# A change to a kernel

A Trainium2 kernel in raw Bass. Each change is traced through the code before it is run; then its result is given, and at the end why.

## The inputs

From the reference program:

~~~python
kernel_name = 'mk_cond_resid_d4_seqx_r8_9d1346'
~~~

The reference program's inputs, by name, type and shape:

~~~text
x: float32 [16, 128, 256]
cond_2048: float32 [16, 256]
L0_cond_W_emb: float32 [256, 512]
L0_cond_b_emb: float32 [512]
L0_cond_g_norm: float32 [256]
L0_cond_W_qkv: float32 [256, 768]
L0_cond_g_q: float32 [16]
L0_cond_g_k: float32 [16]
L0_cond_W_out: float32 [256, 256]
L1_cond_coupling: float32 [256, 256]
L1_cond_bias: float32 [256]
L2_cond_ada_w: float32 [256, 1536]
L2_cond_ada_b: float32 [1536]
L2_cond_qkv_w: float32 [256, 6144]
L2_cond_qkv_b: float32 [6144]
L2_cond_out_w: float32 [2048, 256]
L2_cond_out_b: float32 [256]
L2_cond_ffn_w1: float32 [256, 1024]
L2_cond_ffn_b1: float32 [1024]
L2_cond_ffn_w2: float32 [1024, 256]
L2_cond_ffn_b2: float32 [256]
L3_cond_W_ih: float32 [256, 768]
L3_cond_W_hh: float32 [256, 768]
L3_cond_b_ih: float32 [768]
L3_cond_b_hh: float32 [768]
~~~

## The kernel

This version passes the check below. Parts that the changes do not touch are left out, as marked.

~~~python
from contextlib import ExitStack
import numpy as np
import concourse.bass as bass
from concourse import mybir
F32 = mybir.dt.float32
F32R = mybir.dt.float32r
F16 = mybir.dt.float16
ACT = mybir.ActivationFunctionType
ALU = mybir.AluOpType
AX_X = mybir.AxisListType.X
MUL, ADD, SUB = ALU.mult, ALU.add, ALU.subtract
P = 128
B, T, D = 16, 128, 256
C = D // P
TOK = B * T
NB = TOK // 512
BB = B // NB
H0, D0 = 16, 16
H2, D2 = 16, 128
FF = 4 * D
DT, EPSILON, ALPHA, BETA, CLAMP = 0.01, 0.08, 0.7, 0.8, 20.0
# ... lines 22 to 25 left out
HS = 64.0
EARLY = 3
AHEAD = 3
# ... lines 29 to 34 stand in the diff
    def __init__(self, eng, sem):
        self.eng, self.sem, self.n = eng, sem, 0
    def __call__(self, ins):
        ins.then_inc(self.sem, 1)
        self.n += 1
        return self.n
    def wait(self, n):
        self.eng.wait_ge(self.sem, n)
def prepare(nc, ctx, a, g):
    sb = lambda name, shape, dt=F32: ctx.enter_context(nc.sbuf_tensor(name, shape, dt))
    sem = lambda name: ctx.enter_context(nc.semaphore(name))
    cond = sb("cond", [B, D])
    rows = sb("rows", [V_ROWS, P])
    x_tok = sb("x_tok", [P, B, D])
    xn_tok = sb("xn_tok", [P, B, D])
    square = sb("square", [P, 2, D])
# ... lines 51 to 53 left out
    w_emb = sb("w_emb", [P, C, 2 * D])
    coup = sb("coup", [P, C, D])
# ... lines 56 to 60 left out
    coup_n = sb("coup_n", [P, C * D])
    gain = sb("gain", [P, C, B])
    d_x = [sem(f"d_x{n}") for n in range(NB)]
# ... lines 64 to 67 left out
    act_chain = sem("act_chain")
    dve_chain = sem("dve_chain")
    rstd_ready = sem("rstd_ready")
# ... lines 71 to 77 stand in the diff
    with nc.Block() as block:
        @block.sync
        def _(sp):
            sp.dma_start(cond[:, :], a["cond_2048"]).then_inc(d_cond, 16)
            for n in range(NB):
                bs = slice(BB * n, BB * n + BB)
                sp.dma_start(x_tok[:, bs, :], x_in[:, bs, :]).then_inc(d_x[n], 16)
            by_chunk = lambda w: w.rearrange("(c p) n -> p c n", p=P)
            sp.dma_start(w_emb[:, :, :], by_chunk(a["L0_cond_W_emb"])).then_inc(d_emb, 16)
# ... lines 87 to 93 stand in the diff
            G = nc.gpsimd
            made(G.memset(g.ident[:, :], 0.0))
            made(G.memset(g.mean_w[:, :], 1.0 / D))
            n = made(G.memset(g.block_w[:, :], 1.0 / D0))
            made.wait(n)
# ... lines 99 to 103 left out
            made.wait(n)
# ... lines 105 to 107 left out
            made.wait(n)
            G.memset(ones_row[:, :], 1.0).then_inc(consts_made, 1)
        @block.scalar
        def _(act):
# ... lines 112 to 114 left out
            for v, w in ((V_GNORM, "L0_cond_g_norm"), (V_BEMB, "L0_cond_b_emb"),
                         (V_BIAS1, "L1_cond_bias"), (V_ADAB, "L2_cond_ada_b"),
# ... lines 117 to 124 left out
            chain = Count(act, act_chain)
            for b in range(B):
                act.wait_ge(d_x[b // BB], 16)
                if b >= 2:
                    chain.wait(b - 1)
                n = chain(A.activation(square[:, b % 2, :], x_tok[:, b, :], ACT.Square,
                                       accum_out=sum_sq[:, b:b + 1]))
            chain.wait(n)
            act.wait_ge(dve_chain, 1)
            n = chain(A.activation(log_ms[:, :], sum_sq[:, :], ACT.Ln, bias=g.eps6[:, :], scale=1.0 / D))
            chain.wait(n)
            A.activation(rstd[:, :], log_ms[:, :], ACT.Exp, scale=-0.5).then_inc(rstd_ready, 1)
            for n in range(2 * NB):
# ... lines 138 to 143 stand in the diff
            chain = Count(dve, dve_chain)
            chain(V.memset(g.eps6[:, :], EPS))
            dve.wait_ge(small_full, 1)
            V.tensor_copy(g.condT[:, :, :], bank[0][:, 0:W1]).then_inc(small_out, 1)
            dve.wait_ge(small_full, 2)
            V.tensor_copy(g.vec[:, :], bank[1][:, 0:V_ROWS]).then_inc(small_out, 1)
# ... lines 150 to 155 left out
            n = chain(V.tensor_scalar(g.coup_scale[:, 3:4], bank[0][:, 0:1], 1e-30, None, ALU.max))
            chain.wait(n)
            for i, step in enumerate((DT / 2, DT, DT / 6)):
                chain(V.tensor_scalar(g.coup_scale[:, i:i + 1], g.coup_scale[:, 3:4], step, None, MUL))
            n = chain(V.reciprocal(coup_inv[:, :], g.coup_scale[:, 3:4]))
            chain.wait(n)
            n = chain(V.tensor_scalar(coup_n[:, :], bank[2][:, :], coup_inv[:, 0:1], None, MUL))
            chain.wait(n)
            n = chain(V.tensor_copy(g.coup_hi[:, :], coup_n[:, :]))
            chain.wait(n)
            chain(V.tensor_tensor(g.coup_lo[:, :], coup_n[:, :], g.coup_hi[:, :], SUB))
            dve.wait_ge(small_full, 6)
            for m in range(2 * C):
                src = bank[1][:, B * m:B * m + B]
                bias = g.vec[:, V_BEMB + m:V_BEMB + m + 1]
                if m < C:
                    n = chain(V.tensor_scalar(gain[:, m, :], src, bias, 1.0, ADD, ADD))
                else:
# ... lines 174 to 194 stand in the diff
            pe.wait_ge(pool_made, 4)
            pe.wait_ge(d_cond, 16)
            for c in range(C):
                last = M.transpose(bank[0][:, B * c:B * c + B], cond[:, P * c:P * c + P], g.ident[0:B, 0:B])
            last.then_inc(small_full, 1)
            pe.wait_ge(d_rows, 16 * 13)
            M.transpose(bank[1][:, 0:V_ROWS], rows[:, :], g.ident[0:V_ROWS, 0:V_ROWS]).then_inc(small_full, 1)
            pe.wait_ge(d_coup, 16)
            for cm in range(C):
                for cn in range(C):
                    o = D * cm + P * cn
                    last = M.transpose(bank[2][:, o:o + P], coup[:, cn, P * cm:P * cm + P], g.ident[:, :])
            last.then_inc(small_full, 1)
            pe.wait_ge(small_out, 3)
            M.transpose(bank[3][0:1, 0:P], coup_abs[:, :], g.ident[:, :]).then_inc(small_full, 1)
            pe.wait_ge(small_out, 4)
            pe.wait_ge(consts_made, 1)
            M.matmul(bank[0][:, 0:1], ones_row[:, :], coup_top[:, :], start=True, stop=True).then_inc(small_full, 1)
            pe.wait_ge(d_emb, 16)
            for m in range(2 * C):
                for c in range(C):
                    last = M.matmul(bank[1][:, B * m:B * m + B], w_emb[:, c, P * m:P * m + P],
                                    g.condT[:, c, :], start=(c == 0), stop=(c == C - 1))
            last.then_inc(small_full, 1)
            def tiles(src, n, out, full):
                c = n // NB
                for i in range(BB):
                    last = M.transpose(out[:, P * i:P * i + P], src[:, BB * (n % NB) + i, P * c:P * c + P],
                                       g.ident[:, :])
                last.then_inc(full, 1)
            for n in range(2 * NB):
                pe.wait_ge(d_x[n % NB], 16)
                if n >= 2:
                    pe.wait_ge(x_out, n - 1)
                tiles(x_tok, n, bank[4 + n % 2], x_full)
# ... lines 230 to 236 stand in the diff
    sem = lambda name: ctx.enter_context(nc.semaphore(name))
    square = sb("square0", [P, 2, 512])
    rstd = [g.x1[:, :, :, :].rearrange("p t c b -> p (t c b)"), g.x2_flat[:, 0:C * TOK]]
# ... lines 240 to 247 left out
    units = [(w, m, n) for w in range(2) for m in range(C) for n in range(NB)]
    bank = g.bank
    def place(t, u):
        w, m, n = units[u]
        return t[:, m, 512 * n:512 * n + 512]
    xm = lambda c, n: g.xm[:, c, BB * n:BB * n + BB, :].rearrange("p b t -> p (b t)")
    with nc.Block() as block:
# ... lines 255 to 258 left out
        def _(pe):
            M = nc.tensor
            pe.wait_ge(g.d_w0, 32)
            def mean_square(u):
                pe.wait_ge(sq_ready, u + 1)
                if u >= 2:
                    pe.wait_ge(log_ready, u - 1)
                M.matmul(bank[4 + u % 2][:, :], g.block_w[:, :], square[:, u % 2, :], start=True,
                         stop=True).then_inc(ms_full, 1)
            for u, (w, m, n) in enumerate(units):
                if u >= 4:
                    pe.wait_ge(raw_out, u - 3)
                for c in range(C):
                    o = D * w + P * m
# ... lines 273 to 281 stand in the diff
                for k in range(2):
                    for c in range(C):
                        last = M.matmul(bank[6 + i % 2][:, D * k:D * k + D], g.xm[:, c, 2 * i + k, :],
                                        g.w_qkv0[:, c, 2 * D:3 * D], start=(c == 0), stop=(c == C - 1))
                last.then_inc(v_full, 1)
        @block.scalar
        def _(act):
            A = nc.scalar
            def logarithm(u):
                act.wait_ge(ms_full, u + 1)
                A.activation(rstd[u // 8][:, 512 * (u % 8):512 * (u % 8) + 512], bank[4 + u % 2][:, :], ACT.Ln,
                             bias=g.eps6[:, :]).then_inc(log_ready, 1)
            for w in range(2):
# ... lines 295 to 303 left out
                for i in range(2):
                    part = rstd[w][:, 2048 * i:2048 * i + 2048]
                    A.activation(part, part, ACT.Exp, scale=-0.5).then_inc(rstd_ready, 1)
# ... lines 307 to 315 left out
        def _(dve):
            V = nc.vector
            chain = Count(dve, dve_chain)
            heads = g.block_w[:, :].rearrange("p (h e) -> p h e", e=D0)
            n = chain(V.tensor_reduce(even[:, :], heads[:, ::2, 0], op=ADD, axis=AX_X))
            chain.wait(n)
            n = chain(V.tensor_scalar(even[:, :], even[:, :], float(D0), None, MUL))
            chain.wait(n)
            n = chain(V.tensor_scalar(odd[:, :], even[:, :], -1.0, 1.0, MUL, ADD))
            chain.wait(n)
            chain(V.tensor_scalar(gains[:, 0:1], g.vec[:, V_GQ:V_GQ + 1], D0 ** -0.5, None, MUL))
            chain(V.tensor_tensor(gains[:, 1:2], g.vec[:, V_GK:V_GK + 1], even[:, :], MUL))
            n = chain(V.tensor_tensor(gains[:, 2:3], g.vec[:, V_GK:V_GK + 1], odd[:, :], MUL))
            chain.wait(n)
            def normalise(dst, src, gain, u):
                dve.wait_ge(rstd_ready, u // 4 + 1)
                return V.scalar_tensor_tensor(place(dst, u), place(src, u), gains[:, gain:gain + 1],
# ... lines 333 to 345 left out
def attend0(nc, ctx, a, g):
    sb = lambda name, shape, dt=F32: ctx.enter_context(nc.sbuf_tensor(name, shape, dt))
    sem = lambda name: ctx.enter_context(nc.semaphore(name))
# ... lines 349 to 353 left out
    o0 = g.xm
    w_res = sb("w_res0", [P, C, D])
    s_full, max_ready, p_ready = sem("s_full"), sem("max_ready"), sem("p_ready")
# ... lines 357 to 363 stand in the diff
    with nc.Block() as block:
# ... lines 365 to 376 stand in the diff
                for i in range(4):
                    for u in (2 * w, 2 * w + 1):
                        b, r = divmod(u, 4)
                        rs = slice(32 * r, 32 * r + 32)
                        last = M.matmul(bank[u % 4][:, T * i:T * i + T], g.q0[rs, i // 2, T * b:T * b + T],
                                        g.k0[i % 2][rs, i // 2, T * b:T * b + T], start=True, stop=True)
                last.then_inc(s_full, 1)
            def turn(u):
# ... lines 385 to 387 left out
                for i in range(4):
                    last = M.transpose(bank[4 + u % 2][:, T * i:T * i + T], prob[:, u % 6, i, :], g.ident[:, :])
                last.then_inc(t_full, 1)
# ... lines 391 to 398 stand in the diff
                    m, e = divmod(i, 2)
                    for u in (2 * w, 2 * w + 1):
                        r = u % 4
                        last = M.matmul(bank[6 + b % 2][32 * r:32 * r + 32, T * m:T * m + T],
# ... lines 403 to 405 left out
            for w in range(U // 2 + 3):
                if w < U // 2:
                    scores(w)
                if 2 <= w < U // 2 + 2:
# ... lines 410 to 415 left out
            for i in range(C * NB):
                m, n = divmod(i, NB)
                if i >= 3:
                    pe.wait_ge(y_out, i - 2)
                for c in range(C):
                    last = M.matmul(bank[i % 3][:, :], w_res[:, c, P * m:P * m + P],
                                    o0[:, c, BB * n:BB * n + BB, :].rearrange("p b t -> p (b t)"),
# ... lines 423 to 425 left out
        def _(dve):
            V = nc.vector
            for c in range(C):
                ws = w_res[:, c, :]
                V.tensor_copy(ws, g.w_out0[:, c, :]).then_inc(w_copied, 1)
# ... lines 431 to 442 stand in the diff
                V.tensor_reduce(neg_max[:, u % 4, :], bank[u % 4][:, :].rearrange("p (h k) -> p h k", h=4),
                                op=ALU.max, axis=AX_X, negate=True).then_inc(max_ready, 1)
# ... lines 445 to 449 left out
            def inverse(u):
                dve.wait_ge(p_ready, u + 1)
                if u >= 4:
                    dve.wait_ge(pn_ready, u - 3)
                V.reciprocal(inv[:, u % 4, :], sums[:, u % 4, :]).then_inc(inv_ready, 1)
            for w in range(U // 2 + 2):
                if w < U // 2:
# ... lines 457 to 470 stand in the diff
                dve.wait_ge(y_full, i + 1)
                V.tensor_tensor(g.x1[:, :, m, bs].rearrange("p t b -> p b t"),
                                bank[i % 3][:, :].rearrange("p (b t) -> p b t", b=BB),
                                g.xT[:, m, bs, :], ADD).then_inc(y_out, 1)
        @block.scalar
        def _(act):
# ... lines 477 to 481 left out
            for u in range(U):
# ... lines 483 to 487 left out
                for i in range(4):
                    last = A.activation(prob[:, u % 6, i, :], bank[u % 4][:, T * i:T * i + T], ACT.Exp,
                                        bias=neg_max[:, u % 4, i:i + 1], accum_out=sums[:, u % 4, i:i + 1])
# ... lines 491 to 496 left out
            for m in range(C):
                act.wait_ge(y_out, NB * (m + 1))
                A.activation(g.drive[:, 0:T, m, :], g.x1[:, :, m, :], ACT.Identity,
                             bias=g.drive_b[:, m:m + 1], scale=DT / 2)
        @block.gpsimd
        def _(pool):
            G = nc.gpsimd
            G.tensor_scalar(g.drive_b[:, :], g.vec[:, V_BIAS1:V_BIAS1 + C], DT / 2,
                            -ALPHA / BETA * DT / 2, MUL, ADD).then_inc(bias_made, 1)
            for u in range(U):
                pool.wait_ge(inv_ready, u + 1)
                G.tensor_tensor(prob[:, u % 6, :, :], prob[:, u % 6, :, :],
# ... lines 509 to 514 stand in the diff
        for k in range(4):
            pe[r + 2 + 2 * k] = ("mean", n, k)
            pe[r + 20 + k] = ("var", n, k)
# ... lines 518 to 535 left out
    for n in range(EARLY):
        for at, item in [(15, ("square", n, 0)), (18, ("square", n, 1)), (25, ("log", n)), (26, ("rstd", n))] + [
                (28 + 2 * k + half, ("modulate", n, k, half)) for k in range(4) for half in range(2)] + [
                (37, ("high", n, 0)), (40, ("high", n, 1))]:
            i = ready(n) + at
# ... lines 541 to 549 left out
def store_tile(sp, g, n, i, src):
    if i % 12 < 8:
        src = src.rearrange("p (g x) -> p g x", g=NB)
    return sp.dma_start(tile_place(g, n, i), src)
def tile_products(nc, g, out, n, i, lo, hi, full):
    hg, k = divmod(i, 12)
    for m in range(lo, hi):
# ... lines 557 to 563 left out
        ins = nc.tensor.matmul(out, stat[w == 2], mov[w == 1], start=(m == 0), stop=(m == 5))
    if hi == 6:
        ins.then_inc(full, 1)
def tile_bias(g, i):
# ... lines 568 to 571 left out
    return g.vec[:, V_QKB + H2 + h:V_QKB + H2 + h + 1]
def scan1(nc, ctx, a, g):
    sb = lambda name, shape, dt=F32: ctx.enter_context(nc.sbuf_tensor(name, shape, dt))
    sem = lambda name: ctx.enter_context(nc.semaphore(name))
# ... lines 576 to 611 left out
        sem(n + "_1") for n in ("mod_ready", "modp_ready", "xh_ready", "xl_ready", "tile_full", "tile_out"))
    d_tile = [sem(f"d_tile{i}") for i in range(RING)]
    xc = sb("xc_1", [P, C, 512])
# ... lines 615 to 620 stand in the diff
    quarter = lambda k: slice(128 * k, 128 * k + 128)
    times = lambda n: slice(TB * n, TB * n + TB)
    f32 = lambda v: float(np.float32(v))
    Q_IN_S2, Q_IN_S3, Q_IN_S4 = f32(1.0 + h), f32(1.0 - h * e), f32(0.5 + h * k * e)
    S2_IN_Y, S3_IN_Y, S4_IN_Y = f32((1.0 + 2 * h * k * e) / 3), f32((2.0 - 2 * h * e) / 3), f32(2.0 / 3)
    want = (2.0 - 2 * h * k * k * e + 2 * h * k * e - 2 * h * e + 1.0) / 3
    Q_IN_Y = (want - S2_IN_Y * (1.0 + Q_IN_S2 - (1.0 + h)) - S3_IN_Y * (1.0 + Q_IN_S3 - (1.0 - h * e))
              - S4_IN_Y * (0.5 + Q_IN_S4 - (0.5 + h * k * e)))
# ... lines 629 to 634 stand in the diff
                if m >= C:
                    sp.wait_ge(wl_ready, 16 * (m - C + 1))
                sp.dma_start(w_raw[:, c, :], w[:, c, H2 * D2 * part:H2 * D2 * (part + 1)]).then_inc(d_w[c], 16)
            for u in range(g.tiles_out):
                sp.wait_ge(tile_out, u + 1)
                store_tile(sp, g, u // TILES, u % TILES, stage[:, u % RING, :]).then_inc(d_tile[u % RING], 16)
# ... lines 641 to 643 left out
        def _(dve):
            V = nc.vector
            STT = V.scalar_tensor_tensor
            cond = g.condT[:, :, :].rearrange("p c b -> p (c b)")
# ... lines 648 to 679 left out
            def piece(i):
                if W_AT + 4 <= i < W_AT + 100:
                    w_low(i - W_AT - 4)
                kind, *of = dve_at.get(i, (None,))
                if kind == "sum":
                    sums(*of)
                elif kind == "centre":
                    centre(*of)
                elif kind == "scaled":
                    scaled(*of)
                elif kind == "low":
                    x_low(*of)
            V.tensor_scalar(g.q_bias[:, :], g.vec[:, V_QKB:V_QKB + H2], D2 ** -0.5, None, MUL).then_inc(qb_made, 1)
            for j in range(T):
# ... lines 694 to 696 left out
                def do(ins):
                    ins.then_inc(dve_done, 1)
# ... lines 699 to 702 left out
                def low(stage):
                    dve.wait_ge(th_ready, 4 * j + stage)
                    V.tensor_tensor(th_lo[:, :], th_f, th_hi[:, :], SUB).then_inc(lo_ready, 1)
                def advance(stage, out, scale, n):
                    piece(4 * j + stage - 1)
                    dve.wait_ge(coupled_ready, 4 * j + stage)
                    after(n)
                    STT(out, coupled, g.coup_scale[:, scale:scale + 1], rest, MUL, ADD).then_inc(s_ready, 1)
                def stage_input(stage):
                    dve.wait_ge(s_ready, 4 * j + stage)
# ... lines 713 to 779 left out
        def _(pool):
            G = nc.gpsimd
            for j in range(T):
                if j:
                    pool.wait_ge(dve_done, ND * j - 1)
                else:
                    pool.wait_ge(init, 2)
# ... lines 787 to 792 stand in the diff
                        last = G.tensor_scalar(xc[:, 1, TB * b:TB * b + TB], xc[:, 1, TB * b:TB * b + TB],
                                               g.ada[:, C + 1, b:b + 1], g.ada[:, 1, b:b + 1], MUL, ADD)
                    last.then_inc(modp_ready, 1)
        @block.scalar
        def _(act):
# ... lines 798 to 806 left out
            def logarithm(n):
                act.wait_ge(var_full, 4 * n + 4)
                A.activation(rstd[:, :], VAR[:, :], ACT.Ln, bias=g.eps6[:, :]).then_inc(log_ready, 1)
            def root(n):
                act.wait_ge(log_ready, n + 1)
                A.activation(rstd[:, :], rstd[:, :], ACT.Exp, scale=-0.5).then_inc(rstd_ready, 1)
            def modulate(n, k, half):
                act.wait_ge(xhat_ready, 8 * n + C * k + 1)
                for b in (4 * k + 2 * half, 4 * k + 2 * half + 1):
                    last = A.activation(xc[:, 0, TB * b:TB * b + TB], xc[:, 0, TB * b:TB * b + TB], ACT.Identity,
                                        bias=g.ada[:, 0, b:b + 1], scale=g.ada[:, C, b:b + 1])
                last.then_inc(mod_ready, 1)
            def x_high(n, c):
                if c == 0:
                    act.wait_ge(mod_ready, 8 * n + 8)
                    if n:
                        act.wait_ge(tile_full, TILES * n)
# ... lines 824 to 829 stand in the diff
                if u >= RING:
                    act.wait_ge(d_tile[u % RING], 16 * (u // RING))
                out, src = stage[:, u % RING, :], TILE_BANK[u % 5][:, :]
                if i % 12 < 8:
                    A.activation(out, src, ACT.Identity, bias=tile_bias(g, i),
                                 scale=D2 ** -0.5 if i % 12 < 4 else 1.0).then_inc(tile_out, 1)
                else:
                    A.activation(out, src, ACT.Copy).then_inc(tile_out, 1)
            def piece(i):
                if W_AT <= i < W_AT + 96 and i % 4 == 0:
                    w_high((i - W_AT) // 4)
                kind, *of = act_at.get(i, (None,))
                if kind == "square":
                    squared(*of)
                elif kind == "log":
                    logarithm(*of)
                elif kind == "rstd":
                    root(*of)
                elif kind == "modulate":
                    modulate(*of)
                elif kind == "high":
# ... lines 851 to 856 stand in the diff
                for i, s in enumerate((y, s2, s3, s4_half)):
                    act.wait_ge(s_ready, 4 * j + i + 1)
                    scale = 2.0 if i == 3 else 1.0
                    A.activation(th_hi[:, :], s, ACT.Tanh, scale=scale).then_inc(hi_ready, 1)
                    A.activation(th_f, s, ACT.Tanh, scale=scale).then_inc(th_ready, 1)
                    piece(4 * j + i)
        @block.tensor
        def _(pe):
            def product(w, th, first, last):
                for c in range(C):
                    for m in range(C):
                        o = D * c + P * m
                        ins = nc.tensor.matmul(coupled[:, B * m:B * m + B], w[:, o:o + P],
                                               th[:, B * c:B * c + B], start=(first and c == 0 and m == 0),
                                               stop=(last and c == C - 1), skip_group_check=True)
                return ins
            def average(out, src, k, full):
                for c in range(C):
                    ins = nc.tensor.matmul(out[:, quarter(k)], g.mean_w[:, :], src(c), start=(c == 0), stop=(c == C - 1))
                ins.then_inc(full, 1)
# ... lines 877 to 885 left out
            def piece(i):
                kind, *of = pe_at.get(i, (None,))
                if kind == "mean":
                    n, k = of
                    pe.wait_ge(x2_ready, 8 * n + C * k + C)
                    average(MEAN, lambda c: g.x2[:, c, 4 * k:4 * k + 4, times(n)], k, mean_full)
                elif kind == "var":
                    n, k = of
                    pe.wait_ge(sq_ready, C * n + C)
# ... lines 895 to 900 stand in the diff
                product(g.coup_lo, th_hi, False, False)
                pe.wait_ge(lo_ready, i + 1)
                product(g.coup_hi, th_lo, False, True).then_inc(coupled_ready, 1)
                piece(i)
def load_unit(sp, g, u, what):
# ... lines 906 to 910 left out
    elif what == "k":
# ... lines 912 to 916 left out
def load_values(sp, g, u, n):
    hg, bg = divmod(u, 4)
    s = u % AHEAD
    values = g.v_dram[n, bg].rearrange("(b t) c -> t b c", b=BB)
    sp.dma_start(g.v2[s][TB * n:TB * n + TB, :, :], values[:, :, 512 * hg:512 * hg + 512]).then_inc(g.d_v[s], 16)
def finish_kv(nc, ctx, a, g):
    sb = lambda name, shape, dt=F32: ctx.enter_context(nc.sbuf_tensor(name, shape, dt))
    sem = lambda name: ctx.enter_context(nc.semaphore(name))
# ... lines 925 to 928 left out
    stage = sb("tile_stage_3", [P, RING, 512])
# ... lines 930 to 937 left out
    bank = g.bank
# ... lines 939 to 943 left out
    def modulate(eng, c, sem_done):
        for h in range(2):
            eng.wait_ge(xhat_ready, C * h + c + 1)
            for b in range(8 * h, 8 * h + 8):
                last = eng.tensor_scalar(xc[:, c, TB * b:TB * b + TB], xc[:, c, TB * b:TB * b + TB],
                                         g.ada[:, C + c, b:b + 1], g.ada[:, c, b:b + 1], MUL, ADD)
            last.then_inc(sem_done, 1)
            yield h
    def evacuate(eng, v, copy):
# ... lines 953 to 955 left out
        copy(stage[:, v % RING, :], bank[3 + v % 5][:, :], todo[v][1]).then_inc(tile_out[v % 2], 1)
    with nc.Block() as block:
        @block.sync
        def _(sp):
# ... lines 960 to 963 left out
            for v, (m, i) in enumerate(todo):
                sp.wait_ge(tile_out[v % 2], v // 2 + 1)
                store_tile(sp, g, m, i, stage[:, v % RING, :]).then_inc(d_tile[v % RING], 16)
# ... lines 967 to 978 left out
        def _(pe):
            M = nc.tensor
# ... lines 981 to 984 left out
            for h in range(2):
                pe.wait_ge(x2_ready, C * h + C)
                for c in range(C):
                    last = M.matmul(bank[1 + h][:, 0:HALF], g.mean_w[:, :], g.x2[:, c, bs(h), late],
# ... lines 989 to 992 left out
            for h in range(2):
                pe.wait_ge(sq_ready, C * h + C)
                for c in range(C):
                    last = M.matmul(bank[1 + h][:, 0:HALF], g.mean_w[:, :], square[:, c, cols(h)],
# ... lines 997 to 1001 left out
            for c in range(C):
                for h in range(H2):
                    last = M.matmul(bank[0][:, c:c + 1], g.ow_raw[:, h, P * c:P * c + P], g.vec[:, V_VB + h:V_VB + h + 1],
# ... lines 1005 to 1010 left out
        def _(dve):
# ... lines 1012 to 1049 left out
            V.tensor_tensor(g.out_b2[:, :], bank[0][:, 0:C], g.vec[:, V_OUTB:V_OUTB + C], ADD).then_inc(bias_made, 1)
# ... lines 1051 to 1055 left out
        def _(act):
            A = nc.scalar
            def copy(out, src, i):
                if i % 12 < 8:
                    return A.activation(out, src, ACT.Identity, bias=tile_bias(g, i),
                                        scale=D2 ** -0.5 if i % 12 < 4 else 1.0)
# ... lines 1062 to 1068 left out
            for h in range(2):
                act.wait_ge(var_full, h + 1)
                A.activation(rstd[:, cols(h)], bank[1 + h][:, 0:HALF], ACT.Ln, bias=g.eps6[:, :]).then_inc(log_ready, 1)
            for h in range(2):
                act.wait_ge(log_ready, h + 1)
                A.activation(rstd[:, cols(h)], rstd[:, cols(h)], ACT.Exp, scale=-0.5).then_inc(rstd_ready, 1)
# ... lines 1075 to 1083 left out
def norm_split(nc, ctx, a, g, tag, scale, shift, xh, xl, loads):
    sb = lambda name, shape, dt=F32: ctx.enter_context(nc.sbuf_tensor(name + tag, shape, dt))
    sem = lambda name: ctx.enter_context(nc.semaphore(name + tag))
    xc = sb("centred", [P, C, NB, 512])
# ... lines 1088 to 1095 left out
    bank = g.bank
# ... lines 1097 to 1110 left out
    with nc.Block() as block:
# ... lines 1112 to 1115 left out
        def _(pe):
            M = nc.tensor
# ... lines 1118 to 1155 left out
        def _(act):
# ... lines 1157 to 1167 left out
            for n in range(0, NB, 2):
                squares(n)
                squares(n + 1)
                for i in range(2):
                    act.wait_ge(var_full, n + i + 1)
                    A.activation(log_var[:, i, :], bank[4 + n + i][:, :], ACT.Ln, bias=g.eps6[:, :]).then_inc(log_ready, 1)
                for i in range(2):
# ... lines 1175 to 1177 left out
                    A.activation(rstd[:, i, :], log_var[:, i, :], ACT.Exp, scale=-0.5).then_inc(rstd_ready, 1)
# ... lines 1179 to 1183 left out
def attend2(nc, ctx, a, g):
    sb = lambda name, shape, dt=F32: ctx.enter_context(nc.sbuf_tensor(name, shape, dt))
    sem = lambda name: ctx.enter_context(nc.semaphore(name))
    HG, UNITS, GROUPS, PR = 4, 16, 64, 4
# ... lines 1188 to 1211 left out
    bank = g.bank
# ... lines 1213 to 1215 left out
    with nc.Block() as block:
# ... lines 1217 to 1229 left out
        def _(pe):
            M = nc.tensor
# ... lines 1232 to 1282 left out
        def _(act):
# ... lines 1284 to 1300 left out
            for i in range(SLOTS + 1):
                if in_range(i):
# ... lines 1303 to 1306 left out
                    for h in range(HG):
                        last = A.activation(prob[:, i % PR, h, :], SB[i % 2][:, T * h:T * h + T], ACT.Exp,
                                            bias=neg_max[:, i % PR, h:h + 1], accum_out=sums[:, i % PR, h:h + 1])
# ... lines 1310 to 1389 left out
def ffn_gru(nc, ctx, a, g, xh, xl, out):
    sb = lambda name, shape, dt=F32: ctx.enter_context(nc.sbuf_tensor(name, shape, dt))
    sem = lambda name: ctx.enter_context(nc.semaphore(name))
# ... lines 1393 to 1427 left out
    bank = g.bank
# ... lines 1429 to 1437 left out
    at = {s: [] for s in range(T)}
# ... lines 1439 to 1470 left out
    def emptied(eng, i):
        kind, n, m = uses[i]
# ... lines 1473 to 1484 left out
    with nc.Block() as block:
        @block.tensor
        def _(pe):
            M = nc.tensor
            def part(outs, parts, lo, hi):
                for i in range(lo, hi):
# ... lines 1491 to 1493 left out
                    ins = M.matmul(bank_, s, m, start=(first and w == 0), stop=(last and w == 2))
                    if outs[k] is not None and w == 2:
                        ins.then_inc(outs[k], 1)
# ... lines 1497 to 1552 left out
            def product(out_, gate, w, state, last):
                for c in range(C):
                    for k in range(C):
                        o = D * gate + P * k
                        ins = M.matmul(out_[:, B * k:B * k + B], w[:, c, o:o + P], state[:, B * c:B * c + B],
# ... lines 1558 to 1605 left out
        def _(act):
            A = nc.scalar
            def gelu(n, m):
# ... lines 1609 to 1612 left out
                A.activation(act_f[:, u % 3, :], FB[i % 3][:, :], ACT.Gelu,
                             bias=g.vec[:, V_B1 + m:V_B1 + m + 1]).then_inc(gelu_ready, 1)
# ... lines 1615 to 1625 left out
            def gates_out(n, m):
                i = banked["gi", n, m]
                act.wait_ge(fill_full, i + 1)
                if m < 2 * C:
                    dst, bias = gi_hi[:, n % 2, :, m, :], b_rz[:, m:m + 1]
                else:
                    dst, bias = gi_n[:, n % 2, :, m - 2 * C, :], g.vec[:, V_BIH + m:V_BIH + m + 1]
                A.activation(dst, FB[i % 3][:, :].rearrange("p (b t) -> p t b", b=B), ACT.Identity, bias=bias).then_inc(gi_out, 1)
            def turned(lap, q, i):
# ... lines 1635 to 1637 left out
                A.activation(o_sb[:, q, :], FB[i % 3][:, 0:D], ACT.Copy).then_inc(o_out, 1)
            A.activation(warm[:, :], g.eps6[:, :], ACT.Gelu)
            act.wait_ge(g.d_ff, 32)
            for stage, hi, lo in pieces:
                A.activation(hi, stage, ACT.Copy).then_inc(wh_ready, 1)
            for m in range(M1):
# ... lines 1644 to 1648 left out
                if m in (4, 5):
                    A.activation(w_hh[:, m - 4, :], g.w_h[:, m - 4, :], ACT.Copy, scale=HS).then_inc(wh_hi, 1)
# ... lines 1651 to 1654 left out
            for s in range(T):
# ... lines 1656 to 1659 left out
                A.activation(tr[:, :], RB[:, 0:W], ACT.Tanh, scale=0.5 / HS).then_inc(r_ready, 1)
# ... lines 1661 to 1663 left out
                A.activation(tz[:, :], ZB[:, 0:W], ACT.Tanh, scale=0.5 / HS).then_inc(z_ready, 1)
                act.wait_ge(pre_ready, s + 1)
                A.activation(cand[:, :], pre[:, :], ACT.Tanh).then_inc(cand_ready, 1)
                for kind, n, m, _, hi in at[s - 1] if s else ():
# ... lines 1668 to 1672 left out
                    elif kind == "out":
# ... lines 1674 to 1677 left out
            for q in (0, 2):
                act.wait_ge(fill_full, len(uses) + q + 1)
                act.wait_ge(d_out[q], 64 * (LAPS - 1))
                A.activation(o_sb[:, q, :], FB[(len(uses) + q) % 3][:, 0:D], ACT.Copy).then_inc(o_out, 1)
# ... lines 1682 to 1684 left out
        def _(dve):
            V = nc.vector
            STT = V.scalar_tensor_tensor
            cond = g.condT[:, :, :].rearrange("p c b -> p (c b)")
# ... lines 1689 to 1693 left out
            def gated(n, m):
# ... lines 1695 to 1698 left out
                STT(y_gated[:, m, :].rearrange("p (b t) -> p b t", b=B), YB[m][:, :].rearrange("p (b t) -> p b t", b=B),
                    g.vec[:, V_B2 + m:V_B2 + m + 1], g.ada[:, 5 * C + m, :].unsqueeze(2).broadcast_to([P, B, TB]),
# ... lines 1701 to 1715 left out
            for i, (stage, hi, lo) in enumerate(pieces):
                dve.wait_ge(wh_ready, i + 1)
                V.tensor_tensor(lo, stage, hi.bitcast(F32), SUB).then_inc(wl_ready, 1)
# ... lines 1719 to 1785 left out
            V.tensor_copy(o_sb[:, 1, :], FB[(len(uses) + 1) % 3][:, 0:D]).then_inc(o_last, 1)
            dve.wait_ge(fill_full, len(uses) + 4)
            dve.wait_ge(d_out[3], 64 * (LAPS - 1))
            V.tensor_copy(o_sb[:, 3, :], YB[0][:, 0:D]).then_inc(o_last, 1)
        @block.gpsimd
        def _(pool):
# ... lines 1792 to 1794 left out
            G.tensor_tensor(b_rz[:, :], g.vec[:, V_BIH:V_BIH + G3], g.vec[:, V_BHH:V_BHH + G3], ADD).then_inc(bhn_made, 1)
            for c in range(C):
                G.tensor_copy(b_hf[:, B * c:B * c + B],
                              g.vec[:, V_BHH + 2 * C + c:V_BHH + 2 * C + c + 1].broadcast_to([P, B])).then_inc(init, 1)
# ... lines 1799 to 1829 left out
def layers(nc, a, out):
    g = Shared()
    with ExitStack() as whole:
        def sb(ctx, name, shape, dt=F32):
            return ctx.enter_context(nc.sbuf_tensor(name, shape, dt))
        sem = lambda name: whole.enter_context(nc.semaphore(name))
        g.bank = [whole.enter_context(nc.psum_tensor(f"bank{i}", [P, 512], F32)) for i in range(8)]
# ... lines 1837 to 1840 left out
        g.condT = sb(whole, "condT", [P, C, B])
        g.vec = sb(whole, "vec", [P, V_ROWS])
        g.coup_scale = sb(whole, "coup_scale", [P, 4])
        g.coup_hi = sb(whole, "coup_hi", [P, C * D], F16)
        g.coup_lo = sb(whole, "coup_lo", [P, C * D], F16)
        g.gain0 = sb(whole, "gain0", [P, C, B])
        g.shift0 = sb(whole, "shift0", [P, C, B])
        g.ada = sb(whole, "ada", [P, 6 * C, B])
# ... lines 1849 to 1851 left out
        g.d_w0, g.d_ada = sem("d_w0"), sem("d_ada")
# ... lines 1853 to 1855 left out
        g.x2_dram = nc.dram_tensor("x2_in", [P, C, B, T], F32, kind="Internal").ap()
        with ExitStack() as scan:
            g.x1 = sb(scan, "x1", [P, T, C, B])
            g.drive = sb(scan, "drive", [P, T + 1, C, B])
# ... lines 1860 to 1866 stand in the diff
                    prepare(nc, ctx, a, g)
                g.q0 = sb(layer0, "q0", [P, C, TOK])
                g.k0 = [sb(layer0, f"k0_{i}", [P, C, TOK]) for i in range(2)]
                g.v0 = sb(layer0, "v0", [P, 2, B, D])
# ... lines 1871 to 1874 left out
            g.q_dram, g.k_dram = (nc.dram_tensor(n, [4, NB, P, 4, 4, 128], F32, kind="Internal").ap()
                                  for n in ("queries", "keys"))
            g.v_dram = nc.dram_tensor("values", [4, NB, P, H2 * D2], F32, kind="Internal").ap()
# ... lines 1878 to 1880 left out
            first = g.x1[:, :, :, :].rearrange("p t c b -> p (t c b)").rearrange(
                "p (s h n b t) -> p s h n b t", s=2, h=4, n=4, b=BB)
            g.q_raw, g.k2 = [first[:, 0]], [first[:, 1]]
            g.v2 = [sb(scan, "v2_0", [P, BB, 512])[:, :, :]]
# ... lines 1885 to 1897 left out
        with ExitStack() as last:
            g.keep_area = sb(last, "keep_area", [P, 3 * TB * 2 * C * B])
            g.stage_area = sb(last, "stage_area", [P, 2 * C * FF + 2 * C * 3 * D])
            g.x2_in = g.keep_area[:, 0:C * TOK].rearrange("p (c b t) -> p c b t", c=C, b=B)
            o, areas = 0, []
            for k, n in ((C, FF), (FF // P, D), (C, 3 * D), (C, 3 * D)):
# ... lines 1904 to 1915 left out
_INS = ["x", "cond_2048", "L0_cond_W_emb", "L0_cond_b_emb", "L0_cond_g_norm", "L0_cond_W_qkv", "L0_cond_g_q",
        "L0_cond_g_k", "L0_cond_W_out", "L1_cond_coupling", "L1_cond_bias", "L2_cond_ada_w", "L2_cond_ada_b",
        "L2_cond_qkv_w", "L2_cond_qkv_b", "L2_cond_out_w", "L2_cond_out_b", "L2_cond_ffn_w1", "L2_cond_ffn_b1",
        "L2_cond_ffn_w2", "L2_cond_ffn_b2", "L3_cond_W_ih", "L3_cond_W_hh", "L3_cond_b_ih", "L3_cond_b_hh"]
def kernel(**inputs):
# ... lines 1921 to 1926 left out
    for name in _INS:
        a = _np.ascontiguousarray(inputs[name])
        arrays[f"in_{name}_dram"] = a
        aps[name] = nc.dram_tensor(f"in_{name}_dram", a.shape, _mybir.dt.from_np(a.dtype), kind="ExternalInput").ap()
    out = nc.dram_tensor("out_0_dram", (B, T, D), F32, kind="ExternalOutput").ap()
# ... lines 1932 to 1934 left out
~~~

## The check

Each version is built for the chip and then run in the instruction-level simulator with its race detector on. The run must end, and the outputs must be finite and agree with the reference within bounds. A version can fail by a data race, a semaphore race, a deadlock, NaN or inf, wrong values, a read of memory that it has not written, or a refusal by the build. The simulator fills memory that was never written with NaN and refuses most reads of bytes that still belong to an earlier tile.

## Change 1, to the kernel above

~~~diff
--- before.py
+++ after.py
@@ -29,6 +29,7 @@
 RING = 6
 TILES = 3 * H2
 W_AT = 20
+ADA_AT = 6
 V_GNORM, V_BEMB, V_BIAS1, V_ADAB, V_QKB, V_OUTB, V_B1, V_B2, V_GQ, V_GK, V_BIH, V_BHH, V_VB, V_ROWS = (
     0, 2, 6, 8, 20, 52, 54, 62, 64, 65, 66, 72, 78, 94)
 class Count:
@@ -71,7 +72,8 @@
     xn_ready = sem("xn_ready")
     small_full = sem("small_full")
     small_out = sem("small_out")
-    xn_full, xn_out = sem("xn_full"), sem("xn_out")
+    xn_full, xn_out = sem("xn_full"), [sem(f"xn_out{i}") for i in range(2)]
+    gains_made = sem("gains_made")
     x_full, x_out = sem("x_full"), sem("x_out")
     x_in = a["x"].rearrange("b t f -> t b f")
     bank = g.bank
@@ -87,7 +89,6 @@
             sp.dma_start(coup[:, :, :], by_chunk(a["L1_cond_coupling"])).then_inc(d_coup, 16)
             sp.dma_start(g.w_qkv0[:, :, :], by_chunk(a["L0_cond_W_qkv"])).then_inc(g.d_w0, 16)
             sp.dma_start(g.w_out0[:, :, :], by_chunk(a["L0_cond_W_out"])).then_inc(g.d_w0, 16)
-            sp.dma_start(g.ada_w[:, :, :], by_chunk(a["L2_cond_ada_w"])).then_inc(g.d_ada, 16)
         @block.gpsimd
         def _(pool):
             made = Count(pool, pool_made)
@@ -138,6 +139,15 @@
                 act.wait_ge(x_full, n + 1)
                 A.activation(g.xT[:, n // NB, BB * (n % NB):BB * (n % NB) + BB, :],
                              bank[4 + n % 2][:, :], ACT.Copy).then_inc(x_out, 1)
+            act.wait_ge(gains_made, 1)
+            for n in range(1, 2 * NB, 2):
+                act.wait_ge(xn_full, n + 1)
+                c = n // NB
+                for i in range(BB):
+                    b = BB * (n % NB) + i
+                    last = A.activation(g.xm[:, c, b, :], bank[6 + n % 2][:, P * i:P * i + P], ACT.Identity,
+                                        scale=g.gain0[:, c, b:b + 1], bias=g.shift0[:, c, b:b + 1])
+                last.then_inc(xn_out[1], 1)
         @block.vector
         def _(dve):
             V = nc.vector
@@ -174,21 +184,21 @@
                     chain(V.tensor_scalar(g.shift0[:, m - C, :], src, bias, None, ADD))
             chain.wait(n)
             for c in range(C):
-                n = chain(V.tensor_scalar(g.gain0[:, c, :], gain[:, c, :],
-                                          g.vec[:, V_GNORM + c:V_GNORM + c + 1], None, MUL))
+                last = V.tensor_scalar(g.gain0[:, c, :], gain[:, c, :], g.vec[:, V_GNORM + c:V_GNORM + c + 1], None, MUL)
+            last.then_inc(gains_made, 1)
             dve.wait_ge(rstd_ready, 1)
             for b in range(B):
                 V.tensor_scalar(xn_tok[:, b, :], x_tok[:, b, :], rstd[:, b:b + 1], None,
                                 MUL).then_inc(xn_ready, 1)
-            chain.wait(n)
-            for n in range(2 * NB):
+            dve.wait_ge(gains_made, 1)
+            for n in range(0, 2 * NB, 2):
                 dve.wait_ge(xn_full, n + 1)
                 c = n // NB
                 for i in range(BB):
                     b = BB * (n % NB) + i
                     last = V.tensor_scalar(g.xm[:, c, b, :], bank[6 + n % 2][:, P * i:P * i + P],
                                            g.gain0[:, c, b:b + 1], g.shift0[:, c, b:b + 1], MUL, ADD)
-                last.then_inc(xn_out, 1)
+                last.then_inc(xn_out[0], 1)
         @block.tensor
         def _(pe):
             M = nc.tensor
@@ -230,7 +240,7 @@
             for n in range(2 * NB):
                 pe.wait_ge(xn_ready, BB * (n % NB) + BB)
                 if n >= 2:
-                    pe.wait_ge(xn_out, n - 1)
+                    pe.wait_ge(xn_out[n % 2], n // 2)
                 tiles(xn_tok, n, bank[6 + n % 2], xn_full)
 def project0(nc, ctx, a, g):
     sb = lambda name, shape, dt=F32: ctx.enter_context(nc.sbuf_tensor(name, shape, dt))
@@ -273,9 +283,12 @@
                     last = M.matmul(bank[u % 4][:, :], g.w_qkv0[:, c, o:o + P], xm(c, n),
                                     start=(c == 0), stop=(c == C - 1))
                 last.then_inc(raw_full, 1)
-                if u:
+                if 1 <= u <= 8:
                     mean_square(u - 1)
-            mean_square(len(units) - 1)
+                elif u >= 12:
+                    mean_square(u - 4)
+            for u in range(12, len(units)):
+                mean_square(u)
             for i in range(B // 2):
                 if i >= 2:
                     pe.wait_ge(v_out, i - 1)
@@ -357,7 +370,6 @@
     inv_ready, pn_ready = sem("inv_ready"), sem("pn_ready")
     t_full, t_out, o_full, o_out = sem("t_full"), sem("t_out"), sem("o_full"), sem("o_out")
     w_made, y_full, y_out = sem("w_made"), sem("y_full"), sem("y_out")
-    ada_full, ada_out = sem("ada_full"), sem("ada_out")
     bias_made, w_copied = sem("bias_made"), sem("w_copied")
     bank = g.bank
     U = B * 4
@@ -365,12 +377,6 @@
         @block.tensor
         def _(pe):
             M = nc.tensor
-            pe.wait_ge(g.d_ada, 16)
-            for m in range(6 * C):
-                for c in range(C):
-                    last = M.matmul(bank[7][:, B * m:B * m + B], g.ada_w[:, c, P * m:P * m + P],
-                                    g.condT[:, c, :], start=(c == 0), stop=(c == C - 1))
-            last.then_inc(ada_full, 1)
             def scores(w):
                 if w >= 2:
                     pe.wait_ge(p_ready, 2 * w - 2)
@@ -391,8 +397,6 @@
             def weigh(w):
                 b = w // 2
                 pe.wait_ge(t_out, 2 * w + 2)
-                if b == 1:
-                    pe.wait_ge(ada_out, 1)
                 if w % 2 == 0 and b >= 2:
                     pe.wait_ge(o_out, b - 1)
                 for i in range(4):
@@ -431,12 +435,8 @@
                 dve.wait_ge(w_copied, c + 1)
                 sl = slice(P * c, P * c + P)
                 V.tensor_tensor(w_res[:, c, sl], g.w_out0[:, c, sl], g.ident[:, :], ADD).then_inc(w_made, 1)
-            dve.wait_ge(ada_full, 1)
-            for m in range(6 * C):
-                one = 1.0 if m // C in (1, 4) else 0.0
-                last = V.tensor_scalar(g.ada[:, m, :], bank[7][:, B * m:B * m + B],
-                                       g.vec[:, V_ADAB + m:V_ADAB + m + 1], one, ADD, ADD)
-            last.then_inc(ada_out, 1)
+            for m in (2, 8):
+                V.tensor_scalar(g.vec[:, V_ADAB + m:V_ADAB + m + 2], g.vec[:, V_ADAB + m:V_ADAB + m + 2], 1.0, None, ADD)
             def top(u):
                 if u >= 4:
                     dve.wait_ge(p_ready, u - 3)
@@ -457,14 +457,14 @@
                     dve.wait_ge(s_full, w + 1)
                     top(2 * w)
                     top(2 * w + 1)
+                if 1 <= w <= U // 2:
+                    inverse(2 * w - 2)
                 if w >= 2:
                     turned(2 * w - 4)
-                if w < U // 2:
-                    inverse(2 * w)
+                if 1 <= w <= U // 2:
+                    inverse(2 * w - 1)
                 if w >= 2:
                     turned(2 * w - 3)
-                if w < U // 2:
-                    inverse(2 * w + 1)
             for i in range(C * NB):
                 m, n = divmod(i, NB)
                 bs = slice(BB * n, BB * n + BB)
@@ -509,6 +509,9 @@
                                 inv[:, u % 4, :].unsqueeze(2).broadcast_to([P, 4, T]), MUL).then_inc(pn_ready, 1)
 def plan():
     pe, act, dve = {}, {}, {}
+    for m in range(6 * C):
+        pe[ADA_AT + m] = ("ada", m)
+        act[ADA_AT + m + 1] = ("ada", m)
     ready = lambda n: 4 * TB * (n + 1)
     for n in range(EARLY):
         r = ready(n)
@@ -615,6 +618,8 @@
     square = sb("square_1", [P, C, 512])
     rstd = sb("rstd_1", [P, 512])
     stage = sb("tile_stage", [P, RING, 512])
+    ada_w = stage[:, :, :].rearrange("p u x -> p (u x)").rearrange("p (c n) -> p c n", c=C)
+    ada_full, ada_out = sem("ada_full"), sem("ada_out")
     w_raw = g.x2_flat[:, 0:C * H2 * D2].rearrange("p (c n) -> p c n", c=C)
     pe_at, act_at, dve_at, g.tiles_out = plan()
     MEAN, VAR, TILE_BANK = g.bank[1], g.bank[2], g.bank[3:8]
@@ -629,6 +634,7 @@
     with nc.Block() as block:
         @block.sync
         def _(sp):
+            sp.dma_start(ada_w, a["L2_cond_ada_w"].rearrange("(c p) n -> p c n", p=P)).then_inc(g.d_ada, 16)
             w = a["L2_cond_qkv_w"].rearrange("(c p) n -> p c n", p=P)
             for m in range(6):
                 part, c = divmod(m, C)
@@ -787,6 +793,8 @@
                 G.tensor_scalar(p_scaled, p, P_IN_P, None, MUL).then_inc(pool_done, 1)
                 G.tensor_scalar(g3, drive[:, W1 * j:W1 * j + W1], 1.0 / 3, None, MUL).then_inc(pool_done, 1)
                 n, at = divmod(j - TB - 7, TB)
+                if n == 0 and at == 0:
+                    pool.wait_ge(ada_out, 6 * C)
                 for k in ((0,), (1, 2), (3,))[at] if n >= 0 and at < 3 else ():
                     pool.wait_ge(xhat_ready, 8 * n + C * k + 2)
                     for b in range(4 * k, 4 * k + 4):
@@ -824,6 +832,10 @@
                 else:
                     act.wait_ge(modp_ready, 4 * n + 4)
                 A.activation(g.x_hi[:, c, :], xc[:, c, :], ACT.Copy).then_inc(xh_ready, 1)
+            def modulation(m):
+                act.wait_ge(ada_full, m + 1)
+                A.activation(g.ada[:, m, :], g.bank[6 + m % 2][:, B * m:B * m + B], ACT.Identity,
+                             bias=g.vec[:, V_ADAB + m:V_ADAB + m + 1]).then_inc(ada_out, 1)
             def evacuate(n, i):
                 u = TILES * n + i
                 act.wait_ge(tile_full, u + 1)
@@ -851,6 +863,8 @@
                     x_high(*of)
                 elif kind == "out":
                     evacuate(*of)
+                elif kind == "ada":
+                    modulation(*of)
             act.wait_ge(qb_made, 1)
             A.activation(warm[:, :], g.eps6[:, :], ACT.Tanh)
             for j in range(T):
@@ -895,6 +909,16 @@
                     average(VAR, lambda c: square[:, c, quarter(k)], k, var_full)
                 elif kind == "tile":
                     half_tile(*of)
+                elif kind == "ada":
+                    m, = of
+                    if m == 0:
+                        pe.wait_ge(g.d_ada, 16)
+                    if m >= 2:
+                        pe.wait_ge(ada_out, m - 1)
+                    for c in range(C):
+                        ins = nc.tensor.matmul(g.bank[6 + m % 2][:, B * m:B * m + B], ada_w[:, c, P * m:P * m + P],
+                                               g.condT[:, c, :], start=(c == 0), stop=(c == C - 1))
+                    ins.then_inc(ada_full, 1)
             for i in range(4 * T):
                 pe.wait_ge(hi_ready, i + 1)
                 product(g.coup_hi, th_hi, True, False)
@@ -1860,7 +1884,6 @@
             with ExitStack() as layer0:
                 g.w_out0 = sb(layer0, "w_out0", [P, C, D])
                 g.w_qkv0 = sb(layer0, "w_qkv0", [P, C, 3 * D])
-                g.ada_w = sb(layer0, "ada_w", [P, C, 6 * D])
                 g.xT = sb(layer0, "xT", [P, C, B, T])
                 g.xm = sb(layer0, "xm", [P, C, B, T])
                 with ExitStack() as ctx:
~~~

### Trace

1. The hunks, in order.
- New constant `ADA_AT = 6`.
- `prepare`: `xn_out` becomes two semaphores, and `gains_made` is added.
- The `ada_w` DMA leaves `prepare`.
- ACT gains an odd-n loop that empties bank 7 into `g.xm`.
- DVE's gain loop loses `chain` and signals `gains_made`; DVE keeps even n (bank 6). PE waits on `xn_out[n % 2]`.
- `project0`: the PE order of `mean_square` changes (banks 4, 5).
- `attend0`: the ada matmuls, `ada_full`/`ada_out` and bank 7's use for ada go. DVE adds 1.0 to four `g.vec` columns, and `inverse` moves later.
- `plan`: entries "ada" on PE at 6..17 and on ACT at 7..18.
- `scan1`: `ada_w` becomes a view of `stage`; a DMA, PE matmuls into banks 6/7, ACT writes of `g.ada` and a Pool wait are added.
- `layers`: `g.ada_w` goes.

2. `prepare`, gains. Does anything order `shift0` ahead of its readers? In the m loop only the m < C branch sets `n`, so the `chain.wait(n)` after it covers `gain` but not `shift0`. The new signal sits on the c=1 `gain0` write. The skill's PSUM page calls the VectorE queue strict FIFO, with an attached increment firing on completion, so the c=0 write and both `shift0` writes precede it. ACT does `act.wait_ge(gains_made, 1)` and DVE `dve.wait_ge(gains_made, 1)`, so both readers are covered. The dropped chain increments had no other printed waiter: ACT's only wait is `dve_chain` ≥ 1, met by the eps6 memset.

3. `prepare`, the split evacuation; NB=4, so n runs 0..7.
- PE at n=2 waits `xn_out[0]` ≥ 1, which DVE's n=0 supplies. n=3 waits `xn_out[1]` ≥ 1, from ACT's n=1. n=6 waits [0] ≥ 3 (n=0,2,4), and n=7 waits [1] ≥ 3 (n=1,3,5).
- Consumers wait `xn_full` ≥ n+1, which only PE increments, in order.
- DVE touches bank 6 only and ACT bank 7 only, each after the fill and before the refill, so no bank is shared at once.
- ACT reaches its new loop after all eight `x_out` copies. PE has filled those before its xn loop, so no cycle arises.
- Writes of `g.xm` are disjoint in (c, b). Reading PSUM with [P,1] scale and bias pointers in Identity is legal on ScalarE.

4. `project0`; 16 units. u=1..8 give squares 0..7; u=9..11 none; u=12..15 give 8..11; the tail gives 12..15. Each comes once, in order, so `sq_ready` u+1, `log_ready` u-1 and `ms_full` keep their meaning. Could the delay deadlock? ACT's and DVE's unit loops are partly left out.
- Matmul 12 needs `raw_out` ≥ 9, that is unit 8 evacuated, and precedes square-mean 8.
- If ACT waits for log 8 right after unit 8's square, mean 8 follows matmul 12, which needs only the evacuation of unit 8.
- A two-slot `square` makes square 10 need mean 8, issued before matmul 13; matmul 14 needs unit 10 out. Matmul 15 needs unit 11 out, and mean 9 follows matmul 13.
- The first half's Exp needs logs 0..7, and mean 7 is still at u=8.
On the printed lines the order runs through.

5. `attend0`, ada removal. The bank 7 wait `ada_out` in `weigh` protected only the removed use. The new DVE instructions hit columns 8+2..8+3 and 8+8..8+9, matching the old `m // C in (1, 4)` (m = 2, 3, 8, 9). Pool reads `g.vec` at V_BIAS1, columns 6..7, which are disjoint. The next printed reader is in `scan1`, a later block. Each column gets 1.0 once.

6. `attend0`, DVE order; U=64. Now w=1 does inverse 0, 1; w=32 does 62, 63; `turned` runs at w=2..33. All 64 inverses occur.
- Could ACT's `sums[u % 4]` slot be overwritten early? ACT's waits are left out, but before `top(2w)` DVE has done inverses through 2w-3, so `max_ready` alone implies inverse u-4 for u=2w and u=2w+1.
- `inv` slots keep `pn_ready` ≥ u-3.
- Cycle: inverse(2w-2) needs exp 2w-2, whose maximum was taken at w-1 and whose scores came at PE's w-1. PE's turn(2w-4) needs Pool's unit 2w-4, whose inverse was done at w-1. PE's loop bound puts weigh(w-3) at w, needing `t_out` 2w-4, so turned(2w-5), done at w-1. All look backwards.
At w=33 only turned(62) and turned(63) remain.

7. `scan1`, `ada_w` bytes. `stage` holds 6·512 = 3072 floats per partition, and C·6·D = 2·1536 = 3072. SP writes it first with `g.d_ada` += 16, and PE waits for 16 at m=0. That semaphore has no other printed use now. Can ACT's `evacuate` overwrite `stage` before the matmuls read it? `evacuate` waits `tile_full`, incremented by a later PE matmul; the skill says MATMULs complete in program order, so all twelve reads are done. The DMA is ordered through the same chain.

8. `scan1`, banks 6/7 and the schedule. m=0 writes bank 6 columns 0..15, m=1 bank 7 columns 16..31. m=2 waits `ada_out` ≥ 1, so ACT has read bank 6. m=11 waits ≥ 10, so m=9 has left bank 7. ACT's m waits `ada_full` ≥ m+1. PE piece 6+m needs ACT items at most 5+m; ACT piece 7+m needs PE piece 6+m, which needs only earlier tanh stages, so no loop. Later tiles use banks 3..7: their operands come through ACT's `x_high`, after m=10 and m=11 were read. Printed plan entries for n=0 start at r=128, and `w_high` at piece 20, clear of 6..18.

9. `scan1`, readers of `g.ada`. Pool waits `ada_out` ≥ 12 at j = 32+7 = 39, before its first read; ACT issues item 11 at piece 18, j=4. ACT's own `modulate` reads rows 0 and 2 with no direct wait on its earlier writes. Does only queue order cover it? It waits `xhat_ready`; that data follows PE means issued after PE waited `ada_out` ≥ 10, covering rows 0 and 2 by a real semaphore chain. Rows used by other layers are read in later blocks. Operand shapes [128,16] with a [P,1] bias from `g.vec`, already incremented, give the old values.

10. Space: `layer0` loses 12 KiB per partition and `scan1` adds no tensor. Semaphore growth is a few names.

11. Weighing: no fault follows from the printed lines. The riskiest new access is `ada_w` living in `stage`, closed by `act.wait_ge(tile_full, u + 1)` behind PE's in-order matmuls. The residue is the left-out waits in `project0` and `attend0`. The forecast is a pass.

Verdict before the run: it passes the check (chance of passing: 87 in 100).

### Result

The version passed the check.

## Why change 1 passed

A near version failed with a data race:

~~~text
PsumBankConflict: PSUM bank conflict (core 0): PE WRITE(bank7) and the earlier Activation READ(bank7) both use PSUM bank 7, partitions 0-31, and nothing orders them: the earlier instruction is Activation instruction #399 and engine PE is only synchronized with Activation instructions through #398.
Prior Instruction I-13099 : ACT Activation wait:S[ada_full]>=1 out=[dt.float32@ada_set:[[192, 128], [1, 16]]] in=[dt.float32@bank7_set:[[512, 128], [1, 16]], dt.float32@vec_set+8:[[94, 128], [1, 1]], 1, 0] func=ActivationFunctionType.Identity  update:S[ada_out]++1
[cut]
~~~

From that version to this one:

~~~diff
--- before.py
+++ after.py
@@ -835,5 +835,5 @@
             def modulation(m):
                 act.wait_ge(ada_full, m + 1)
-                A.activation(g.ada[:, m, :], g.bank[7][:, B * m:B * m + B], ACT.Identity,
+                A.activation(g.ada[:, m, :], g.bank[6 + m % 2][:, B * m:B * m + B], ACT.Identity,
                              bias=g.vec[:, V_ADAB + m:V_ADAB + m + 1]).then_inc(ada_out, 1)
             def evacuate(n, i):
@@ -914,6 +914,8 @@
                     if m == 0:
                         pe.wait_ge(g.d_ada, 16)
+                    if m >= 2:
+                        pe.wait_ge(ada_out, m - 1)
                     for c in range(C):
-                        ins = nc.tensor.matmul(g.bank[7][:, B * m:B * m + B], ada_w[:, c, P * m:P * m + P],
+                        ins = nc.tensor.matmul(g.bank[6 + m % 2][:, B * m:B * m + B], ada_w[:, c, P * m:P * m + P],
                                                g.condT[:, c, :], start=(c == 0), stop=(c == C - 1))
                     ins.then_inc(ada_full, 1)
~~~

The place most easily broken is the new modulation work in `scan1`, where PE fills a PSUM bank that Activation empties while further ada matmuls follow. In this version `g.bank[6 + m % 2]` alternates banks 6 and 7, and `pe.wait_ge(ada_out, m - 1)` for m >= 2 makes PE wait until item m-2, the previous user of the same bank, has been read. For m=2 that is `ada_out` >= 1; for m=11 it is >= 10.

The near version put every m in `g.bank[7]` with no `ada_out` wait on PE. Its message names a PE write to bank 7 against the Activation read that waits `ada_full` >= 1 and reads the first 16 columns, so item m=0. Columns differ between items, yet the conflict stands: the message counts bank 7, partitions 0-31, and the skill's PSUM page says the same, that accesses by two engines must be kept apart by bank and quadrant, not by address. The message, cut as shown, does not print which matmul wrote; it is likely m=1, scheduled in the same piece as Activation's item 0. Of the differing lines, alternation frees m=1 to use the other bank, and the wait protects each reuse.

On a chip. No chip run of this version is shown, and a pass in the simulator leaves that open.

The trace in hindsight. The forecast was right. Step 8 decided it: it names banks 6 and 7 by parity and checks the waits at m=2 and m=11. Step 11 ranked `ada_w` in `stage` as the riskiest access, whereas the near version broke on the bank reuse that step 8 had closed. Steps 4 and 6 rested in part on left-out waits in `project0` and `attend0`; the pass settles, for the simulator, that those orders end without deadlock or race. Step 8's clearance of later tiles in banks 6 and 7 likewise relied on unprinted schedule entries beyond those shown.

To carry over. When small matmuls evacuated by another engine are interleaved into a loop, check for each PSUM bank that the next write waits for the previous read of that bank, even where the columns are disjoint.
